# A change to a kernel

A Trainium2 kernel in raw Bass. Each change is traced through the code before it is run; then its result is given, and at the end why.

## The inputs

From the reference program:

~~~python
kernel_name = 'mk_xattn_ffn_d4_seqx_r4_9b000d'
~~~

The reference program's inputs, by name, type and shape:

~~~text
x: float32 [4, 512, 256]
ctx_1024: float32 [4, 512, 256]
fside_BxSxS2_0: float32 [4, 512, 512]
mask_1x1xSxS2_ik0: int32 [1, 1, 512, 512]
mask_1x1xSxS2_ic1: int32 [1, 1, 512, 512]
L0_xattn_wq: float32 [256, 256]
L0_xattn_bq: float32 [256]
L0_xattn_wk: float32 [256, 256]
L0_xattn_bk: float32 [256]
L0_xattn_wv: float32 [256, 256]
L0_xattn_bv: float32 [256]
L0_xattn_wo: float32 [256, 256]
L0_xattn_bo: float32 [256]
L0_ffn_gate_w: float32 [16, 256]
L0_ffn_w1: float32 [16, 256, 1024]
L0_ffn_w2: float32 [16, 1024, 256]
L1_xattn_w_q: float32 [256, 1024]
L1_xattn_b_q: float32 [1024]
L1_xattn_w_k: float32 [256, 1024]
L1_xattn_b_k: float32 [1024]
L1_xattn_w_v: float32 [256, 1024]
L1_xattn_b_v: float32 [1024]
L1_xattn_w_o: float32 [1024, 256]
L1_xattn_b_o: float32 [256]
L1_xattn_ln_g: float32 [256]
L1_xattn_ln_b: float32 [256]
L1_ffn_gate_w: float32 [32, 256]
L1_ffn_gate_b: float32 [32]
L1_ffn_w1: float32 [32, 257, 1024]
L1_ffn_w2: float32 [32, 1025, 256]
L2_xattn_Wq: float32 [256, 256]
L2_xattn_Wkv: float32 [512, 256]
L2_xattn_Wo: float32 [256, 256]
L2_ffn_gate_w: float32 [256, 8]
L2_ffn_bias: float32 [8]
L2_ffn_up_w: float32 [8, 256, 1024]
L2_ffn_up_b: float32 [8, 1024]
L2_ffn_down_w: float32 [8, 1024, 256]
L2_ffn_down_b: float32 [8, 256]
L2_ffn_sw_up: float32 [256, 1024]
L2_ffn_sb_up: float32 [1024]
L2_ffn_sw_down: float32 [1024, 256]
L2_ffn_sb_down: float32 [256]
L3_xattn_Wk: float32 [256, 256]
L3_xattn_bk: float32 [256]
L3_xattn_Wv: float32 [256, 256]
L3_xattn_bv: float32 [256]
L3_xattn_Wo: float32 [256, 256]
L3_xattn_bo: float32 [256]
L3_xattn_gammas: float32 [16, 1, 1]
L3_ffn_U1: float32 [256, 64]
L3_ffn_V1: float32 [64, 1024]
L3_ffn_b1: float32 [1024]
L3_ffn_U2: float32 [1024, 64]
L3_ffn_V2: float32 [64, 256]
L3_ffn_b2: float32 [256]
~~~

## The kernel

This version passes the check below. Parts that the changes do not touch are left out, as marked.

~~~python
from contextlib import ExitStack
import numpy as np
import concourse.bass as bass
from concourse import mybir
F32 = mybir.dt.float32
BF16 = mybir.dt.bfloat16
I32 = mybir.dt.int32
U32 = mybir.dt.uint32
ALU = mybir.AluOpType
ACT = mybir.ActivationFunctionType
AX = mybir.AxisListType
ds = bass.ds
P = 128
B, S, D = 4, 512, 256
# ... lines 15 to 18 left out
H = 16
# ... lines 20 to 274 left out
def attention(c, tag, dk, qs, ks, vaug, o_dram, mask=None):
# ... lines 276 to 289 left out
    with ExitStack() as ctx:
# ... lines 291 to 320 left out
        with nc.Block() as block:
# ... lines 322 to 353 left out
            def _(pe):
# ... lines 355 to 393 left out
                def weigh(u, i):
                    pe.wait_ge(v_ready, u + 1)
                    wait_pos(pe, o_read, u)
                    for kt in range(TB):
                        if kt % 2 == 0:
                            pe.wait_ge(p_done, u * 2 + (kt // 2 + 1))
                        last = nc.tensor.matmul(op[0:VW, :], vst[:, i % 2, kt, :], pT[:, i % 2, kt, :],
                                                start=(kt == 0), stop=(kt == TB - 1))
                    last.then_inc(oT_done, 1)
                def turn_o(u, i):
                    pe.wait_ge(oT_copied, u + 1)
                    for t in range(TB):
                        last = nc.tensor.transpose(op[:, t * OW:(t + 1) * OW], oT[:, i % 2, t * P:(t + 1) * P],
                                                   c.ident[0:OW, 0:OW])
                    last.then_inc(o_done, 1)
                def body(u, i):
# ... lines 410 to 412 left out
                    if not first:
                        weigh(u + (-1), (i + 7) % 8)
# ... lines 415 to 417 left out
                    if not first:
                        turn_o(u + (-1), (i + 7) % 8)
# ... lines 420 to 423 left out
                weigh(U - 1, 7)
                turn_o(U - 1, 7)
# ... lines 426 to 440 left out
            def _(dve):
# ... lines 442 to 460 left out
                def normalise(u, i):
                    dve.wait_ge(o_done, u + 1)
                    o3 = op[:, 0:TB * OW].rearrange("p (t d) -> p t d", d=OW)[:, :, 0:VW]
                    if mask is not None:
                        dve.wait_ge(amv_done, u + 1)
                        nc.vector.tensor_tensor(amo[:, i % 2, :, :], o3, amv[:, i % 2, :, :], ALU.add
                                                ).then_inc(amo_done, 1)
                        dve.wait_ge(amo_done, u + 1)
                        o3 = amo[:, i % 2, :, :]
                    nc.vector.reciprocal(rden[:, i % 2, :], o3[:, :, dk]).then_inc(rden_done, 1)
                    dve.wait_ge(rden_done, u + 1)
                    if isinstance(u, int):
                        if u % H == 0 and u >= 2 * H:
                            dve.wait_ge(o_stored[(u // H) % 2], 16 * (u // H // 2))
                        to = osb[:, (u // H) % 2 * TB:(u // H) % 2 * TB + TB, (u % H) * dk:(u % H) * dk + dk]
                    else:
                        to = osb[:, ds((u // H) % 2 * TB, TB), ds((u % H) * dk, dk)]
                    nc.vector.tensor_tensor(to, o3[:, :, 0:dk],
                                            rden[:, i % 2, :].unsqueeze(2).to_broadcast([P, TB, dk]), ALU.mult
                                            ).then_inc(o_read, 1)
                def body(u, i):
# ... lines 482 to 484 left out
                    if not (isinstance(u, int) and u < 1):
                        normalise(u + (-1), (i + 7) % 8)
# ... lines 487 to 489 left out
                normalise(U - 1, 7)
            @block.scalar
            def _(act):
# ... lines 493 to 498 left out
                def body(u, i):
                    if not (isinstance(u, int) and u + 1 >= U):
                        rows(u + 1, (i + 1) % 8)
                    for j in range(2):
# ... lines 503 to 507 left out
                        if j == 0 and not (isinstance(u, int) and u < 1):
                            turned_copy(u + (-1), (i + 7) % 8)
                def turned_copy(u, i):
                    act.wait_ge(oT_done, u + 1)
                    wait_pos(act, o_done, u + (-1))
                    nc.scalar.copy(oT[0:VW, i % 2, :], op[0:VW, :]).then_inc(oT_copied, 1)
# ... lines 514 to 516 left out
                turned_copy(U - 1, 7)
# ... lines 518 to 736 left out
def pipelined_by(eng, total, m, body):
    rounds = (total - 4) // m
    for u in range(2):
        body(u, u % m)
    with eng.Fori(0, rounds) as r:
        for i in range(2, m + 2):
            body(r * m + i, i % m)
    for u in range(2 + rounds * m, total):
# ... lines 745 to 1032 left out
def expert_choice(c):
# ... lines 1034 to 1036 left out
    with ExitStack() as ctx:
# ... lines 1038 to 1104 left out
        with ExitStack() as ectx:
# ... lines 1106 to 1115 left out
            M = 6
            with nc.Block() as block:
                @block.sync
                def _(sp):
# ... lines 1120 to 1128 left out
                    pipelined_by(sp, E, M, body)
                @block.tensor
                def _(pe):
# ... lines 1132 to 1156 left out
                    def body(u, i):
                        up(u, i)
                        if not isinstance(u, int) or u > 0:
                            down(u + (-1), (i + M - 1) % M)
                    pipelined_by(pe, E, M, body)
                    down(E - 1, (E - 1) % M)
                @block.scalar
                def _(act):
# ... lines 1165 to 1168 left out
                    pipelined_by(act, E, M, body)
                @block.vector
                def _(dve):
# ... lines 1172 to 1176 left out
                    pipelined_by(dve, E, M, body)
# ... lines 1178 to 1545 left out
            def _(act):
                for b in range(B):
                    act.wait_ge(loaded[b], 16)
                    w = apart[:, b * TB:(b + 1) * TB, :]
                    nc.scalar.activation(w, w, ACT.Sigmoid).then_inc(sig_done, 1)
                for b in range(B):
                    act.wait_ge(sig_done, b + 1)
                    w = apart[:, b * TB:(b + 1) * TB, :]
                    nc.scalar.activation(w, w, ACT.Exp, scale=2.0).then_inc(exp_done, 1)
                act.wait_ge(e_asked, 1)
                nc.scalar.activation(e[:], low[:], ACT.Exp).then_inc(e_done, 1)
                act.wait_ge(l_asked, 1)
                nc.scalar.activation(low[:], e[:], ACT.Ln).then_inc(l_done, 1)
            @block.vector
            def _(dve):
                link = linker(dve, chain)
                dve.wait_ge(cl, 32)
                link(nc.vector.tensor_scalar(neg[:], gam[:], -1.0, None, ALU.mult))
                nc.vector.tensor_scalar(pos[:], gam[:], 0.0, None, ALU.max)
                nc.vector.tensor_tensor(low[:], gam[:], neg[:], ALU.min).then_inc(e_asked, 1)
                for b in range(B):
                    dve.wait_ge(exp_done, b + 1)
                    w = apart[:, b * TB:(b + 1) * TB, :]
                    nc.vector.tensor_tensor(w, w, distance[:], ALU.mult)
                dve.wait_ge(e_done, 1)
                nc.vector.tensor_scalar(e[:], e[:], 1.0, None, ALU.add).then_inc(l_asked, 1)
                dve.wait_ge(l_done, 1)
                link(nc.vector.tensor_tensor(pos[:], pos[:], low[:], ALU.add))
                nc.vector.tensor_tensor(g2[:], pos[:], pos[:], ALU.mult)
def distance_attention(c, tag, qs, ks, vaug, o_dram, mask, apart, g2):
    nc = c.nc
    dk = 16
    HD = H * dk
    VW = dk + 1
    OW = 65
    NP = B * H * TB // 2
    RING = 8
    M = 6
    QPART, KPART = [0, 0, 1, 1, 0, 2], [0, 1, 0, 1, 2, 0]
    ROWS = 6 * dk
    mq, am, vsum, row_mask = mask
    with ExitStack() as ctx:
        qst = c.sb(ctx, tag + "q_stack", [P, RING * S], BF16)
        kst = c.sb(ctx, tag + "k_stack", [P, RING * S], BF16)
        nm1 = c.sb(ctx, tag + "nm1", [P, M, 2], F32)
        nm1c = c.sb(ctx, tag + "nm1c", [P, M, 2], F32)
        ls, lc, rl, sc, mx2, nm2 = (c.sb(ctx, tag + n, [P, M, 2], F32) for n in ("l", "lc", "rl", "sc", "mx2",
                                                                                    "nm2"))
        ex = c.sb(ctx, tag + "first_exp", [P, 2, 2, S + 1], F32)
        fz = c.sb(ctx, tag + "fade", [P, M, 2, S], F32)
        zeros = c.sb(ctx, tag + "zeros", [P, S], F32)
        tiny = c.sb(ctx, tag + "tiny", [P, 1], F32)
        gate = c.sb(ctx, tag + "gate", [P, 1], F32)
        pT = c.sb(ctx, tag + "probs_T", [P, 2, TB, 2 * P], F32)
        vst = c.sb(ctx, tag + "v_unit", [P, 2, TB, VW], F32)
        amv = c.sb(ctx, tag + "amv", [P, 2, 2, VW], F32)
        amo = c.sb(ctx, tag + "amo", [P, 2, 2, VW], F32)
        rden = c.sb(ctx, tag + "rden", [P, 2, 2], F32)
        rdm = c.sb(ctx, tag + "rdm", [P, 2, 2], F32)
        oT = c.sb(ctx, tag + "oT", [OW, 2, 2 * P], F32)
        osb = c.sb(ctx, tag + "o_batch", [P, 2 * TB, HD], F32)
        sps = c.ps(ctx, tag + "scores", [P, 3, 2, 512], F32)
        tp = c.ps(ctx, tag + "probs_tp", [P, TB, P], F32)
        op = c.ps(ctx, tag + "o_acc", [P, 512], F32)
        names = ("group_ready s_done m_done nm_done e_done lc_done rl_done sc_done f_done y_done ln_done z_done "
                 "eff_done clip_done sf_done nm2_done p_done t_done t_copied oT_done oT_copied o_done o_read "
                 "v_ready amv_done amo_done rd_done rdm_done cleared").split()
        sm = {n: c.sem(tag + n) for n in names}
        group_loaded = [c.sem(f"{tag}group_loaded{i}") for i in range(2)]
        o_stored = [c.sem(f"{tag}o_stored{i}") for i in range(2)]
        (group_ready, s_done, m_done, nm_done, e_done, lc_done, rl_done, sc_done, f_done, y_done, ln_done, z_done,
         eff_done, clip_done, sf_done, nm2_done, p_done, t_done, t_copied, oT_done, oT_copied, o_done, o_read,
         v_ready, amv_done, amo_done, rd_done, rdm_done, cleared) = (sm[n] for n in names)
        vflat = vaug[:].rearrange("p t h d -> p (t h d)")
        q3 = qst[:].rearrange("p (h t) -> p h t", t=S)
        k3 = kst[:].rearrange("p (h t) -> p h t", t=S)
        def steps(eng, body):
            rounds = (NP - 2 - M) // M
            for p in range(M):
                body(p, p)
# ... lines 1626 to 1632 stand in the diff
        with nc.Block() as block:
            @block.sync
            def _(sp):
                def load_group(b, hg, wait):
                    half = hg % 2
                    if wait:
                        sp.wait_ge(s_done, wait)
                    for r in range(6):
                        for st, parts, src in ((q3, QPART, qs), (k3, KPART, ks)):
                            sp.dma_start(st[r * dk:(r + 1) * dk, 4 * half:4 * half + 4, :],
                                         src[parts[r], 4 * hg * dk:4 * (hg + 1) * dk, b * S:(b + 1) * S].rearrange(
                                             "(h r) t -> r h t", r=dk)).then_inc(group_loaded[half], 16)
                for g in range(4 * B):
                    load_group(g // 4, g % 4, 8 * (g - 1) if g >= 2 else 0)
                    if g >= 1:
                        sp.wait_ge(group_loaded[(g - 1) % 2], 12 * 16 * ((g - 1) // 2 + 1))
                        sp.sem_inc(group_ready, 1)
                    if g >= 4 and g % 4 == 1:
                        b = g // 4 - 1
                        sp.wait_ge(o_read, 2 * H * (b + 1))
                        sp.dma_start(o_dram[b * S:(b + 1) * S, :].rearrange("(t p) d -> p t d", p=P),
                                     osb[:, (b % 2) * TB:(b % 2 + 1) * TB, :]).then_inc(o_stored[b % 2], 16)
                sp.wait_ge(group_loaded[1], 12 * 16 * 2 * B)
                sp.sem_inc(group_ready, 1)
                sp.wait_ge(o_read, 2 * H * B)
                sp.dma_start(o_dram[(B - 1) * S:B * S, :].rearrange("(t p) d -> p t d", p=P),
                             osb[:, TB:2 * TB, :]).then_inc(o_stored[1], 16)
                for i in range(2):
                    sp.wait_ge(o_stored[i], 16 * B // 2)
            @block.tensor
            def _(pe):
                def scores(p, i):
                    pe.wait_ge(group_ready, p // 8 + 1)
                    wait_pos(pe, sf_done, p * 2 + (-4))
                    slot = (p // 2) % RING
                    for n in range(2):
                        t = 2 * (i % 2) + n
                        nc.tensor.matmul(sps[:, i % 3, n, :], qst[0:ROWS, ds(slot * S + t * P, P)],
                                         kst[0:ROWS, ds(slot * S, S)], start=True, stop=False)
                        last = nc.tensor.matmul(sps[:, i % 3, n, :], c.identb[:], mq[:, t, :], start=False, stop=True)
                    last.then_inc(s_done, 1)
                def turn_probs(p, i, n):
                    pe.wait_ge(p_done, p * 2 + (n + 1))
                    wait_pos(pe, t_copied, p * 2 + n)
                    for kt in range(TB):
                        last = nc.tensor.transpose(tp[:, kt, :], fz[:, i, n, kt * P:(kt + 1) * P], c.ident[:])
                    last.then_inc(t_done, 1)
                def weigh(p, i):
                    pe.wait_ge(v_ready, p + 1)
                    pe.wait_ge(t_copied, p * 2 + 2)
                    wait_pos(pe, o_read, p)
                    for kt in range(TB):
                        last = nc.tensor.matmul(op[0:VW, 0:2 * P], vst[:, i % 2, kt, :], pT[:, i % 2, kt, :],
                                                start=(kt == 0), stop=(kt == TB - 1))
                    last.then_inc(oT_done, 1)
                def turn_o(p, i):
                    pe.wait_ge(oT_copied, p + 1)
                    for n in range(2):
                        last = nc.tensor.transpose(op[:, n * OW:(n + 1) * OW], oT[:, i % 2, n * P:(n + 1) * P],
                                                   c.ident[0:OW, 0:OW])
# ... lines 1693 to 1707 stand in the diff
            @block.gpsimd
            def _(pool):
                def distance(p, i):
                    pool.wait_ge(f_done, p * 2 + 2)
                    w = apart[:, ds((p // (2 * H)) * TB + 2 * (i % 2), 2), :]
                    nc.gpsimd.tensor_tensor(fz[:, i, :, :], fz[:, i, :, :], w, ALU.mult).then_inc(y_done, 1)
                def values(p, i):
                    wait_pos(pool, oT_done, p + (-1))
                    b, h = p // (2 * H), (p // 2) % H
                    nc.gpsimd.tensor_copy(vst[:, i % 2, :, :],
                                          vaug[:, ds(b * TB, TB), ds(h, 1), :].rearrange("p t o d -> p t (o d)")
                                          ).then_inc(v_ready, 1)
                    wait_pos(pool, amo_done, p + (-1))
                    vs = vsum[:, ds(b * (H * VW) + h * VW, VW)].unsqueeze(1).to_broadcast([P, 2, VW])
                    t = 2 * (i % 2)
# ... lines 1723 to 1732 stand in the diff
            def _(act):
                def first_exp(p, i):
                    act.wait_ge(nm_done, p + 1)
                    wait_pos(act, f_done, p * 2 + (-2))
                    for n in range(2):
                        nc.scalar.activation(ex[:, i % 2, n, 1:S + 1], sps[:, i % 3, n, :], ACT.Exp,
                                             bias=nm1c[:, i, n:n + 1], accum_out=ls[:, i, n:n + 1]).then_inc(e_done, 1)
                def fade(p, i):
                    act.wait_ge(y_done, p + 1)
                    act.wait_ge(sc_done, p + 1)
                    for n in range(2):
                        nc.scalar.activation(fz[:, i, n, :], fz[:, i, n, :], ACT.Ln, bias=tiny[:],
                                             scale=sc[:, i, n:n + 1]).then_inc(ln_done, 1)
                    act.wait_ge(ln_done, p * 2 + 2)
                    nc.scalar.activation(fz[:, i, :, :], fz[:, i, :, :], ACT.Exp, scale=0.5).then_inc(z_done, 1)
                    act.wait_ge(z_done, p + 1)
                    nc.scalar.activation(fz[:, i, :, :], fz[:, i, :, :], ACT.Exp, scale=-1.0).then_inc(eff_done, 1)
                def last_exp(p, i):
                    act.wait_ge(nm2_done, p + 1)
                    for n in range(2):
                        nc.scalar.activation(fz[:, i, n, :], fz[:, i, n, :], ACT.Exp, bias=nm2[:, i, n:n + 1]
                                             ).then_inc(p_done, 1)
                def turned_copy(p, i):
                    act.wait_ge(oT_done, p + 1)
# ... lines 1757 to 1766 stand in the diff
                        last_exp(p + (-1), (i - 1) % M)
                nc.scalar.preload_act_table_set("natural_log_exp_and_others")
                act.wait_ge(cleared, 1)
                first_exp(0, 0)
                steps(act, body)
            @block.vector
            def _(dve):
                nc.vector.memset(oT[:], 0.0)
                nc.vector.memset(zeros[:], 0.0)
                nc.vector.memset(ex[:, :, :, 0:1], 0.0)
                nc.vector.memset(tiny[:], 1e-18).then_inc(cleared, 1)
                dve.wait_ge(cleared, 1)
                def maxima(p, i):
                    dve.wait_ge(s_done, p + 1)
                    for n in range(2):
                        nc.vector.tensor_reduce(nm1[:, i, n:n + 1], sps[:, i % 3, n, :], AX.X, ALU.max, negate=True
                                                ).then_inc(m_done, 1)
                    dve.wait_ge(m_done, p * 2 + 2)
                    nc.vector.tensor_scalar(nm1c[:, i, :], nm1[:, i, :], -MASKED_L3 / 10, None, ALU.min
                                            ).then_inc(nm_done, 1)
                def behind(p, i):
                    dve.wait_ge(e_done, p * 2 + 2)
                    nc.vector.tensor_scalar(lc[:, i, :], ls[:, i, :], 1e-30, None, ALU.max).then_inc(lc_done, 1)
                    nc.vector.tensor_tensor_scan(fz[:, i, 0, :], ex[:, i % 2, 0, 0:S], zeros[:], 0.0, ALU.add, ALU.max
                                                 ).then_inc(f_done, 1)
                    dve.wait_ge(lc_done, p + 1)
                    nc.vector.reciprocal(rl[:, i, :], lc[:, i, :]).then_inc(rl_done, 1)
                    nc.vector.tensor_tensor_scan(fz[:, i, 1, :], ex[:, i % 2, 1, 0:S], zeros[:], 0.0, ALU.add, ALU.max
                                                 ).then_inc(f_done, 1)
                    dve.wait_ge(rl_done, p + 1)
                    nc.vector.tensor_scalar(sc[:, i, :], rl[:, i, :], g2[:, ds((p // 2) % H, 1)], None, ALU.mult
                                            ).then_inc(sc_done, 1)
                def faded(p, i):
                    dve.wait_ge(eff_done, p + 1)
                    nc.vector.tensor_scalar(fz[:, i, :, :], fz[:, i, :, :], 1e-5, None, ALU.max).then_inc(clip_done, 1)
                    dve.wait_ge(clip_done, p + 1)
                    nc.vector.memset(gate[:], 0.0)
                    for n in range(2):
                        nc.vector.tensor_tensor_reduce(fz[:, i, n, :], fz[:, i, n, :], sps[:, i % 3, n, :], 1.0, -3e38,
                                                       ALU.mult, ALU.max, mx2[:, i, n:n + 1]).then_inc(sf_done, 1)
                    dve.wait_ge(sf_done, p * 2 + 2)
                    nc.vector.tensor_scalar(nm2[:, i, :], mx2[:, i, :], -1.0, -MASKED_L3 * 1e-6, ALU.mult, ALU.min
                                            ).then_inc(nm2_done, 1)
                def copy_probs(p, i, n):
                    dve.wait_ge(t_done, p * 2 + (n + 1))
                    if n == 0:
                        wait_pos(dve, oT_done, p + (-1))
                    nc.vector.tensor_copy(pT[:, i % 2, :, n * P:(n + 1) * P], tp[:]).then_inc(t_copied, 1)
                def normalise(p, i):
                    dve.wait_ge(o_done, p + 1)
                    dve.wait_ge(amv_done, p + 1)
                    o3 = op[:, 0:2 * OW].rearrange("p (t d) -> p t d", d=OW)[:, :, 0:VW]
                    nc.vector.tensor_tensor(amo[:, i % 2, :, :], o3, amv[:, i % 2, :, :], ALU.add).then_inc(amo_done, 1)
                    dve.wait_ge(amo_done, p + 1)
                    nc.vector.reciprocal(rden[:, i % 2, :], amo[:, i % 2, :, dk]).then_inc(rd_done, 1)
                    dve.wait_ge(rd_done, p + 1)
                    t = 2 * (i % 2)
                    nc.vector.tensor_tensor(rdm[:, i % 2, :], rden[:, i % 2, :], row_mask[:, t:t + 2], ALU.mult
                                            ).then_inc(rdm_done, 1)
                    dve.wait_ge(rdm_done, p + 1)
                    b, h = p // (2 * H), (p // 2) % H
                    if isinstance(p, int):
                        if b >= 2 and h == 0 and t == 0:
                            dve.wait_ge(o_stored[b % 2], 16 * (b // 2))
                    to = osb[:, ds((b % 2) * TB + t, 2), ds(h * dk, dk)]
                    nc.vector.tensor_tensor(to, amo[:, i % 2, :, 0:dk],
# ... lines 1833 to 1846 stand in the diff
                        copy_probs(p + (-2), (i - 2) % M, 1)
                maxima(0, 0)
                maxima(1, 1)
                behind(0, 0)
                steps(dve, body)
def distance_layer(c):
    nc, dram = c.nc, c.dram
    tag = "L3x_"
    dk, HD, MT = 16, D, KD
    qs = c.scratch(tag + "q_parts", (3, HD, N), BF16)
    ks = c.scratch(tag + "k_parts", (3, HD, N), BF16)
    o_dram = c.scratch(tag + "o", (N, HD), F32)
    with ExitStack() as ctx:
        vaug = c.sb(ctx, tag + "v_aug", [P, NT, H, dk + 1], F32)
        mq = c.sb(ctx, tag + "mask_q", [P, TB, S], BF16)
        am = c.sb(ctx, tag + "all_masked", [P, TB], F32)
        vsum = c.sb(ctx, tag + "v_sum", [P, B * H * (dk + 1)], F32)
        row_mask = c.sb(ctx, tag + "row_mask", [P, TB], F32)
        apart = c.sb(ctx, tag + "apart", [P, NT, S], F32)
        g2 = c.sb(ctx, tag + "g2", [P, H], F32)
        loaded = c.sem(tag + "w_loaded")
        with ExitStack() as wctx:
            layer_norm(c, wctx, tag)
            wk = c.sb(wctx, tag + "wk", [P, KD, HD], F32)
            wv = c.sb(wctx, tag + "wv", [P, KD, HD], F32)
            bk = c.sb(wctx, tag + "bk", [P, MT], F32)
            bks = c.sb(wctx, tag + "bks", [P, MT], F32)
            bv = c.sb(wctx, tag + "bv", [1, HD], F32)
            mload = c.sem(tag + "mask_loaded")
            mi = c.sb(wctx, tag + "mask_i", [P, TB, S], I32)
            with nc.Block() as block:
                @block.sync
                def _(sp):
                    for w, n in ((wk, "L3_wkT"), (wv, "L3_wvT")):
                        sp.dma_start(w[:], dram[n].rearrange("(k p) n -> p k n", p=P)).then_inc(loaded, 16)
                    sp.dma_start(bk[:], dram["L3_bk"]).then_inc(loaded, 16)
                    sp.dma_start(bv[:], dram["L3_bv"]).then_inc(loaded, 16)
                    sp.dma_start(row_mask[:], dram["row_mask"]).then_inc(loaded, 16)
                    sp.dma_start(mi[:], dram["mask1"].rearrange("(t p) k -> p t k", p=P)).then_inc(mload, 16)
                @block.vector
                def _(dve):
                    dve.wait_ge(loaded, 16 * 5)
                    nc.vector.tensor_scalar(bks[:], bk[:], 0.25, None, ALU.mult)
                    dve.wait_ge(mload, 16)
                    nc.vector.tensor_scalar(mq[:], mi[:], 0.0, MASKED_L3, ALU.is_equal, ALU.mult)
            jobs = [(wk, m, c.xnT, bks[:, m:m + 1], 0.25, 0, m) for m in range(MT)]
            jobs += [(wk, m, c.ctxT, bk[:, m:m + 1], 1.0, 1, m) for m in range(MT)]
            project_split(c, ctx, tag, jobs, loaded, 5, (qs, ks))
            project_values(c, tag, wv, bv, vaug, dk, loaded, 5)
        prepare_all_masked(c, tag, dk, vaug, (mq, None, am, vsum))
        distance_weights(c, ctx, tag, apart, g2)
        distance_attention(c, tag, qs, ks, vaug, o_dram, (mq, am, vsum, row_mask), apart, g2)
    project_out(c, tag, HD, o_dram, "L3_woT", "L3_bo", None)
def store_output(c, out):
    nc = c.nc
    with ExitStack() as ctx:
        stored = c.sem("x_stored")
        with nc.Block() as block:
            @block.sync
            def _(sp):
                sp.dma_start(out.rearrange("(t p) d -> p t d", p=P), c.x[:]).then_inc(stored, 16)
                sp.wait_ge(stored, 16)
def build(nc, dram, out, layers):
    with ExitStack() as ctx:
        c = Core(nc, dram, ctx)
        load_resident(c)
        if "L0x" in layers:
            attention_layer(c, "L0x_", 16, ("L0_wqT", "L0_bq", "L0_wkT", "L0_bk", "L0_wvT", "L0_bv", "L0_woT",
                                            "L0_bo"), 0.25, mask=("mask0", "mask0T"))
            c.end_layer()
        if "L0f" in layers:
            top1_experts(c)
            c.end_layer()
        if "L1x" in layers:
            attention_layer(c, "L1x_", 64, ("L1_wq", "L1_bq", "L1_wk", "L1_bk", "L1_wv", "L1_bv", "L1_wo",
                                            "L1_bo"), 0.125, ln=("L1_ln_g", "L1_ln_b"))
            c.end_layer()
        if "L1f" in layers:
            expert_choice(c)
            c.end_layer()
        if "L2x" in layers:
            attention_layer(c, "L2x_", 16, ("L2_wqT", None, "L2_wkT", None, "L2_wvT", None, "L2_woT", None), 1.0,
# ... lines 1929 to 2017 left out
~~~

## The check

Each version is built for the chip and then run in the instruction-level simulator with its race detector on. The run must end, and the outputs must be finite and agree with the reference within bounds. A version can fail by a data race, a semaphore race, a deadlock, NaN or inf, wrong values, a read of memory that it has not written, or a refusal by the build. The simulator fills memory that was never written with NaN and refuses most reads of bytes that still belong to an earlier tile.

## Change 1, to the kernel above

~~~diff
--- before.py
+++ after.py
@@ -1626,7 +1626,7 @@
             with eng.Fori(0, rounds) as r:
                 for i in range(M, 2 * M):
                     body(r * M + i, i % M)
-            for p in range(M + rounds * M, NP + 3):
+            for p in range(M + rounds * M, NP + 4):
                 body(p, p % M)
         def there(p):
             return not isinstance(p, int) or 0 <= p < NP
@@ -1693,15 +1693,16 @@
                     last.then_inc(o_done, 1)
                 def body(p, i):
                     j = (i - 2) % M
+                    if there(p + (-4)):
+                        turn_o(p + (-4), (i - 4) % M)
                     if there(p + (-2)):
                         turn_probs(p + (-2), j, 0)
                     if there(p + (-3)):
-                        turn_o(p + (-3), (i - 3) % M)
+                        weigh(p + (-3), (i - 3) % M)
                     if there(p + 2):
                         scores(p + 2, (i + 2) % M)
                     if there(p + (-2)):
                         turn_probs(p + (-2), j, 1)
-                        weigh(p + (-2), j)
                 scores(0, 0)
                 scores(1, 1)
                 steps(pe, body)
@@ -1723,10 +1724,10 @@
                     nc.gpsimd.tensor_tensor(amv[:, i % 2, :, :], am[:, t:t + 2].unsqueeze(2).to_broadcast([P, 2, VW]),
                                             vs, ALU.mult).then_inc(amv_done, 1)
                 def body(p, i):
+                    if there(p + (-3)):
+                        values(p + (-3), (i - 3) % M)
                     if there(p + 1):
                         distance(p + 1, (i + 1) % M)
-                    if there(p + (-2)):
-                        values(p + (-2), (i - 2) % M)
                 distance(0, 0)
                 steps(pool, body)
             @block.scalar
@@ -1757,10 +1758,10 @@
                     wait_pos(act, o_done, p + (-1))
                     nc.scalar.copy(oT[0:VW, i % 2, :], op[0:VW, 0:2 * P]).then_inc(oT_copied, 1)
                 def body(p, i):
+                    if there(p + (-4)):
+                        turned_copy(p + (-4), (i - 4) % M)
                     if there(p + 1):
                         first_exp(p + 1, (i + 1) % M)
-                    if there(p + (-3)):
-                        turned_copy(p + (-3), (i - 3) % M)
                     if there(p):
                         fade(p, i)
                     if there(p + (-1)):
@@ -1833,14 +1834,14 @@
                                             rdm[:, i % 2, :].unsqueeze(2).to_broadcast([P, 2, dk]), ALU.mult
                                             ).then_inc(o_read, 1)
                 def body(p, i):
+                    if there(p + (-4)):
+                        normalise(p + (-4), (i - 4) % M)
                     if there(p + (-1)):
                         faded(p + (-1), (i - 1) % M)
                     if there(p + (-2)):
                         copy_probs(p + (-2), (i - 2) % M, 0)
                     if there(p + 1):
                         behind(p + 1, (i + 1) % M)
-                    if there(p + (-3)):
-                        normalise(p + (-3), (i - 3) % M)
                     if there(p + 2):
                         maxima(p + 2, (i + 2) % M)
                     if there(p + (-2)):
~~~

### Trace

1. Hunks, in diff order.
- `steps`: the tail becomes `range(M + rounds * M, NP + 4)`, one more trip on every engine that calls `steps`.
- PE `body`: `turn_o` moves to p-4 and goes first; `weigh` moves to p-3, between the two `turn_probs`. Touches `op`, `oT`, `pT`, `vst`; oT_done, o_done.
- Pool `body`: `values` moves to p-3 and precedes `distance`. Touches `vst`, `amv`; v_ready, amv_done.
- ACT `body`: `turned_copy` moves to p-4 and goes first. Touches `oT`, `op`; oT_copied.
- DVE `body`: `normalise` moves to p-4 and goes first. Touches `op`, `amo`, `rden`, `rdm`, `osb`; amo_done, o_read.

2. Trip counts. `NP = B * H * TB // 2` is 4·16·4/2 = 128, with TB = S/P = 4. `rounds` = (128-2-6)//6 = 20. The prologue is p=0..5, the loop 6..125, the tail 126..131. At p=131, p-4 = 127, the last pair. At p=130, `weigh(127)` and `values(127)` run. In the loop p-4 is at least 2 and p+2 at most 127, so `there` returning True for expressions is harmless. Every pair gets exactly one call of each helper (`turn_probs` and `copy_probs`: one for each n).

3. Slot indices. `(i - 4) % M` and `(i - 3) % M` with M=6 keep p mod 2 and p mod 3, so `i % 2` still names the pair's own half. At p=6, pair 2 gets i=2; at p=131, i=5 and (5-4)%6 = 1 = 127 mod 6. Correct.

4. Is the single `op` bank still handed over in order? `weigh(k)` has `wait_pos(pe, o_read, k)`, so `normalise(k-1)` has completed. `turned_copy(k)` has `act.wait_ge(oT_done, k + 1)`, `turn_o(k)` has `pe.wait_ge(oT_copied, k + 1)`, and `normalise(k)` has `dve.wait_ge(o_done, k + 1)`. The chain weigh, copy, transpose, read, next weigh is closed by completion increments attached to the engine instructions. The Trainium skill's PSUM page makes any two engines on one bank and quadrant a collision, and here no two accesses overlap. `weigh` starts with `start=(kt == 0)`, so stale bits from the transposes are cleared.

5. Is `pT` overwritten too early now that `weigh` is a trip later? In trip p, `copy_probs(p-2, 0)` writes half p%2, last read by `weigh(p-4)`. It waits `wait_pos(dve, oT_done, p + (-1))` with its pair p-2, that is oT_done ≥ p-3, which is `weigh(p-4)` complete. The n=1 copy follows on the same queue. `weigh(p-3)`, possibly running beside it, reads the other half and waits t_copied ≥ 2(p-3)+2. Safe.

6. `vst` and `amv`. `values(k)` waits oT_done ≥ k-1, so `weigh(k-2)` has finished with that half, and amo_done ≥ k-1, so the add of `normalise(k-2)` has read `amv`. Consumers wait `v_ready` ≥ k+1 and `amv_done` ≥ k+1. Both directions are covered.

7. `oT`. `turned_copy(k)` waits o_done ≥ k-1, so `turn_o(k-2)` is done. Rows VW..64 come from `memset(oT[:], 0.0)`, which precedes the `cleared` increment ACT waits on. On DVE, the `amo` add is waited on before its readers, and `rden`, `rdm` have their own waits.

8. Could the new order deadlock? Steady trip p:
- ACT `turned_copy(p-4)` needs `weigh(p-4)`, in PE trip p-1.
- PE `turn_o(p-4)` then needs only that copy.
- DVE `normalise(p-4)` needs that transpose and amv_done from Pool trip p-1.
- PE `turn_probs(p-2,0)` needs p_done from ACT trip p-1 and t_copied from DVE trip p-1.
- PE `weigh(p-3)` needs Pool `values(p-3)`, first in Pool trip p, whose waits are oT_done ≥ p-4 and amo_done ≥ p-4 (PE trip p-2, DVE trip p-1). It also needs o_read ≥ p-3, from DVE's first item in trip p.
- PE `scores(p+2)` needs sf_done ≥ 2p, from `faded(p-1)`, second on DVE. That waits eff_done ≥ p, ACT trip p-1.
- DVE `copy_probs(p-2,0)` needs the PE transpose, placed before `weigh`. `behind(p+1)` needs `first_exp(p+1)`, second on ACT, which needs nm_done from DVE trip p-1.
- PE `turn_probs(p-2,1)` needs `copy_probs(p-2,0)`; `maxima(p+2)` needs `scores(p+2)`.
- ACT `fade(p)` needs y_done ≥ p+1 and sc_done ≥ p+1, both trip p-1. `last_exp(p-1)` needs `faded(p-1)`.
- Pool `distance(p+1)` needs `behind(p+1)`, which never waits on Pool's trip p except through nothing earlier than `maxima`.
All edges go back a trip or upward within one. No cycle.

9. First trips. At p=2 PE does `turn_probs(0,·)` and `scores(4)`. At p=3 `weigh(0)` needs v_ready ≥ 1 from Pool's `values(0)` at p=3. At p=4 copy, transpose and normalise of pair 0 run. The body of `wait_pos` is left out; the threshold arguments 0 and -1 reach it as they already did.

10. Does SP stall on the later o_read? At g=5 SP increments group_ready to 5, then waits o_read ≥ 32. `normalise(31)` is now in trip 35; PE there needs `scores(36)` behind it, group 4, available. Trip 35's own `scores(37)` is also group 4. Group 5 begins at pair 40. The same slack holds at g=9 and 13. The final wait of 128 is met at p=131.

11. `osb` reuse. At pair 64, p is an expression, so the `o_stored` wait is not emitted. What orders the b=0 store's read? It is issued at g=5, before the loads of groups 6 to 8 on SP; `scores(64)` waits group_ready ≥ 9, raised after group 8's full count. By the Trainium skill's DMA page, a later completed descriptor on one engine's queue implies earlier ones have finished reading. Store rows (128 partitions) and load rows (16) both give k=16, so all engines agree. Pair 64's normalise is now one trip later, which widens the margin. Tail pairs 122..127 have h ≥ 13, so no `o_stored` wait arises there.

12. Other shared buffers. `fz` slot of pair k is reused by `behind(k+6)` in trip k+5, after `copy_probs(k,1)` in trip k+2. `sps` ordering is by sf_done, untouched. Each semaphore keeps one producer queue and rising thresholds. No operand shape or allocation changed.

13. Weighing. No fault found. The riskiest move is `weigh` one trip later against `pT`, closed by `wait_pos(dve, oT_done, p + (-1))`; the front placement of `normalise` is closed by `turn_o` also being first. The version is expected to pass.

Verdict before the run: it passes the check (chance of passing: 93 in 100).

### Result

The version passed the check.

## Why change 1 passed

A near version deadlocked:

~~~text
DeadlockException: Deadlock detected!
simulate(): machine quiescent with 30 timeline(s) still parked — deadlock:
  core 0 I-14870: parked on SemWait { wait: SyncWait { sync_type: semaphore, id: 237, ant_name: Some("L3x_s_done"), wait_mode: sem_ge_imm, wait_value: Some(8), wait_reg: None }, receive_overhead_ns: 0 }
  core 0 I-15164: parked on SemWait { wait: SyncWait { sync_type: semaphore, id: 103, ant_name: Some("L3x_o_read"), wait_mode: sem_ge_imm, wait_value: Some(1), wait_reg: None }, receive_overhead_ns: 29 }
[cut]
~~~

From that version to this one:

~~~diff
--- before.py
+++ after.py
@@ -1694,10 +1694,10 @@
                 def body(p, i):
                     j = (i - 2) % M
+                    if there(p + (-4)):
+                        turn_o(p + (-4), (i - 4) % M)
                     if there(p + (-2)):
                         turn_probs(p + (-2), j, 0)
                     if there(p + (-3)):
                         weigh(p + (-3), (i - 3) % M)
-                    if there(p + (-4)):
-                        turn_o(p + (-4), (i - 4) % M)
                     if there(p + 2):
                         scores(p + 2, (i + 2) % M)
@@ -1759,8 +1759,8 @@
                     nc.scalar.copy(oT[0:VW, i % 2, :], op[0:VW, 0:2 * P]).then_inc(oT_copied, 1)
                 def body(p, i):
+                    if there(p + (-4)):
+                        turned_copy(p + (-4), (i - 4) % M)
                     if there(p + 1):
                         first_exp(p + 1, (i + 1) % M)
-                    if there(p + (-4)):
-                        turned_copy(p + (-4), (i - 4) % M)
                     if there(p):
                         fade(p, i)
@@ -1835,4 +1835,6 @@
                                             ).then_inc(o_read, 1)
                 def body(p, i):
+                    if there(p + (-4)):
+                        normalise(p + (-4), (i - 4) % M)
                     if there(p + (-1)):
                         faded(p + (-1), (i - 1) % M)
@@ -1843,6 +1845,4 @@
                     if there(p + 2):
                         maxima(p + 2, (i + 2) % M)
-                    if there(p + (-4)):
-                        normalise(p + (-4), (i - 4) % M)
                     if there(p + (-2)):
                         copy_probs(p + (-2), (i - 2) % M, 1)
~~~

The easiest break is the one `op` bank on PE. `weigh(p-3)` carries `wait_pos(pe, o_read, p)`, so it needs `normalise(p-4)`, which needs `turn_o(p-4)`. All three now sit in the same trip. `turn_o(p + (-4), ...)` ahead of `weigh(p + (-3), ...)` keeps the chain open, and `normalise` first on DVE keeps it from standing behind `maxima(p+2)`.

The near version had `turn_o` after `weigh`. In trip 4, `weigh(1)` waits for o_read ≥ 1. That needs `normalise(0)`, which waits for o_done ≥ 1 from `turn_o(0)`, queued behind `weigh(1)` on PE. The message's `L3x_o_read` wait of 1 fits only that `weigh(1)`. PE had then issued scores 0 to 5, so s_done stops at 6. The `L3x_s_done` wait of 8 is likely SP's `load_group` at g=2.

The DVE move is needed too (not run alone). With `normalise(p-4)` after `maxima(p+2)`, DVE would wait for `scores(p+2)`, which PE issues after `weigh(p-3)`, which waits for that `normalise`. The ACT order closes no cycle in the printed waits.

The rule comes from the code: a wait on a PE queue must not depend on an instruction behind it.

The trace in hindsight. The forecast was right. Step 8 decided it: `turn_o(p-4)` needs only the copy, and `weigh(p-3)` needs o_read ≥ p-3 "from DVE's first item in trip p". Step 13 named `pT` as riskiest, but also gave `turn_o` first as what closes `normalise`.

The numbers recount: 128 pairs, 20 rounds, a tail of 126 to 131, o_read ≥ 32 met in trip 35, group_ready ≥ 9 for pair 64. 

Steps 2 and 9 lean on left-out lines: the value of TB and the body of `wait_pos`. The pass settles the simulator's deadlock doubt of steps 8 and 10. For the store order in step 11, the chip still rests on the DMA page's read-order statement.

To carry over. When stages that share one PSUM bank are shifted by a trip, check on every in-order queue that the stage freeing the bank for the old item, and all it waits on, is issued before the new item's wait for it.
